# A change to a kernel

A Trainium2 kernel in Tile. Each change is traced through the code before it is run; then its result is given, and at the end why.

## The reference

~~~python
import numpy as np
import jax
import jax.numpy as jnp
def _softmax(x, axis=-1):
    return jax.nn.softmax(x, axis=axis)
def _gelu(x):
    return jax.nn.gelu(x, approximate=True)
def _silu(x):
    return jax.nn.silu(x)
def _sigmoid(x):
    return jax.nn.sigmoid(x)
def _layernorm(x, axis=-1, eps=1e-05):
    m = jnp.mean(x, axis=axis, keepdims=True)
    v = jnp.var(x, axis=axis, keepdims=True)
    return (x - m) / jnp.sqrt(v + eps)
def _scatter_add(tgt, idx, src, axis=0):
    return tgt.at[idx].add(src)
def _segment_sum(src, seg, n):
    return jax.ops.segment_sum(src, seg, n)
kernel_name = 'mk_recurrent_d1_jaxref_r4_273680'
def setup_inputs(seed: int=0):
    np.random.seed(seed)
    _w = jnp.asarray
    def _L0_attn_setup():
        import jax, jax.numpy as jnp
        import numpy as np
        B, S, D, H, DOUT = (4, 512, 256, 4, 256)
        key = jax.random.key(seed)
        ks = jax.random.split(key, 11)
        x = jax.random.normal(ks[0], (B, S, D), dtype=jnp.float32)
        phase = jax.random.normal(ks[1], (H, D), dtype=jnp.float32) * 0.02
        sc = 1.0 / np.sqrt(D)
        Wq = jax.random.normal(ks[2], (D, H * D), dtype=jnp.float32) * sc
        bq = jnp.zeros((H * D,), dtype=jnp.float32)
        Wk = jax.random.normal(ks[3], (D, H * D), dtype=jnp.float32) * sc
        bk = jnp.zeros((H * D,), dtype=jnp.float32)
        Wv = jax.random.normal(ks[4], (D, H * D), dtype=jnp.float32) * sc
        bv = jnp.zeros((H * D,), dtype=jnp.float32)
        Wo = jax.random.normal(ks[5], (H * D, DOUT), dtype=jnp.float32) / np.sqrt(H * D)
        bo = jnp.zeros((DOUT,), dtype=jnp.float32)
        return {'x': x, 'phase': phase, 'Wq': Wq, 'bq': bq, 'Wk': Wk, 'bk': bk, 'Wv': Wv, 'bv': bv, 'Wo': Wo, 'bo': bo}
    _L0_attn_in = _L0_attn_setup()
    def _L0_ffn_setup():
        import jax, jax.numpy as jnp
        import numpy as np
        B, T, D, E, FF, K = (4, 256, 256, 8, 512, 2)
        SINKHORN_ITERS = 3
        def _sinkhorn(log_alpha, iters=SINKHORN_ITERS):
            for _ in range(iters):
                log_alpha = log_alpha - jax.nn.logsumexp(log_alpha, axis=-1, keepdims=True)
                log_alpha = log_alpha - jax.nn.logsumexp(log_alpha, axis=-2, keepdims=True)
            gates = jnp.exp(log_alpha)
            return gates / (jnp.sum(gates, axis=-1, keepdims=True) + 1e-08)
        key = jax.random.key(seed)
        ks = jax.random.split(key, 7)
        scale = 0.02
        return {'x': jax.random.normal(ks[0], (B, T, D), dtype=jnp.float32), 'router_w': jax.random.normal(ks[1], (E, D), dtype=jnp.float32) * scale, 'router_b': jnp.zeros((E,), dtype=jnp.float32), 'temperature': jnp.ones((1,), dtype=jnp.float32) * 0.5, 'wg': jax.random.normal(ks[2], (E, D, FF), dtype=jnp.float32) * scale, 'wp': jax.random.normal(ks[3], (E, D, FF), dtype=jnp.float32) * scale, 'wo': jax.random.normal(ks[4], (E, FF, D), dtype=jnp.float32) * scale}
    _L0_ffn_in = _L0_ffn_setup()
    _d = {'L0_attn_x': _L0_attn_in['x'], 'L0_attn_phase': _L0_attn_in['phase'], 'L0_attn_Wq': _L0_attn_in['Wq'], 'L0_attn_bq': _L0_attn_in['bq'], 'L0_attn_Wk': _L0_attn_in['Wk'], 'L0_attn_bk': _L0_attn_in['bk'], 'L0_attn_Wv': _L0_attn_in['Wv'], 'L0_attn_bv': _L0_attn_in['bv'], 'L0_attn_Wo': _L0_attn_in['Wo'], 'L0_attn_bo': _L0_attn_in['bo'], 'L0_ffn_router_w': _L0_ffn_in['router_w'], 'L0_ffn_router_b': _L0_ffn_in['router_b'], 'L0_ffn_temperature': _L0_ffn_in['temperature'], 'L0_ffn_wg': _L0_ffn_in['wg'], 'L0_ffn_wp': _L0_ffn_in['wp'], 'L0_ffn_wo': _L0_ffn_in['wo']}
    _x0 = _d['L0_attn_x']
    _d['L0_attn_x'] = jax.random.normal(jax.random.fold_in(jax.random.key(seed), 1), (8, 1024, 256), dtype=_x0.dtype)
    del _x0
    return _d
def reference(L0_attn_x, L0_attn_phase, L0_attn_Wq, L0_attn_bq, L0_attn_Wk, L0_attn_bk, L0_attn_Wv, L0_attn_bv, L0_attn_Wo, L0_attn_bo, L0_ffn_router_w, L0_ffn_router_b, L0_ffn_temperature, L0_ffn_wg, L0_ffn_wp, L0_ffn_wo):
    def _L0_attn_ref(x, phase, Wq, bq, Wk, bk, Wv, bv, Wo, bo):
        import jax, jax.numpy as jnp
        import numpy as np
        B, S, D, H, DOUT = (4, 512, 256, 4, 256)
        b, s, d = x.shape
        h = phase.shape[0]
        q = (x @ Wq + bq).reshape(b, s, h, d)
        k = (x @ Wk + bk).reshape(b, s, h, d)
        v = (x @ Wv + bv).reshape(b, s, h, d)
        c, sn = (jnp.cos(phase), jnp.sin(phase))
        qr, qi = (q * c, q * sn)
        kr, ki = (k * c, k * sn)
        scale = 1.0 / np.sqrt(d)
        scores = (jnp.einsum('bshd,bsgd->bshg', qr, kr) + jnp.einsum('bshd,bsgd->bshg', qi, ki)) * scale
        attn = jax.nn.softmax(scores, axis=-1)
        out = jnp.einsum('bshg,bsgd->bshd', attn, v)
        out = jnp.swapaxes(out, 1, 2).reshape(b, s, h * d)
        return out @ Wo + bo
    def _L0_ffn_ref(x, router_w, router_b, temperature, wg, wp, wo):
        import jax, jax.numpy as jnp
        import numpy as np
        B, T, D, E, FF, K = (4, 256, 256, 8, 512, 2)
        SINKHORN_ITERS = 3
        def _sinkhorn(log_alpha, iters=SINKHORN_ITERS):
            for _ in range(iters):
                log_alpha = log_alpha - jax.nn.logsumexp(log_alpha, axis=-1, keepdims=True)
                log_alpha = log_alpha - jax.nn.logsumexp(log_alpha, axis=-2, keepdims=True)
            gates = jnp.exp(log_alpha)
            return gates / (jnp.sum(gates, axis=-1, keepdims=True) + 1e-08)
        temp = jnp.maximum(temperature, 0.1)
        scores = (jnp.einsum('btd,ed->bte', x, router_w) + router_b) / temp
        gates = _sinkhorn(scores)
        topk_vals, topk_idx = jax.lax.top_k(gates, K)
        topk_gates = topk_vals / (jnp.sum(topk_vals, axis=-1, keepdims=True) + 1e-08)
        g = jax.nn.relu(jnp.einsum('btd,edf->btef', x, wg))
        p = jnp.einsum('btd,edf->btef', x, wp)
        all_out = jnp.einsum('btef,efd->bted', g * p, wo)
        gathered = jnp.take_along_axis(all_out, topk_idx[..., None], axis=2)
        expert_out = jnp.sum(gathered * topk_gates[..., None], axis=2)
        return x + expert_out
    x = L0_attn_x
    xn = _layernorm(x, axis=-1)
    s = _L0_attn_ref(xn, L0_attn_phase, L0_attn_Wq, L0_attn_bq, L0_attn_Wk, L0_attn_bk, L0_attn_Wv, L0_attn_bv, L0_attn_Wo, L0_attn_bo)
    g = _silu(_L0_ffn_ref(xn, L0_ffn_router_w, L0_ffn_router_b, L0_ffn_temperature, L0_ffn_wg, L0_ffn_wp, L0_ffn_wo))
    x = x + s * g
    return x
_drawn_inputs = setup_inputs
def setup_inputs(seed=0):
    import zlib
    import numpy as np
    out = dict(_drawn_inputs(seed))
    spreads = {'L0_attn_bq': (0.0, 0.363),
     'L0_attn_bk': (0.0, 0.357),
     'L0_attn_bv': (0.0, 0.1),
     'L0_attn_bo': (0.0, 0.1),
     'L0_ffn_router_b': (0.0, 0.8)}
    factors = {'L0_attn_phase': 8.0,
     'L0_ffn_router_w': 7.379,
     'L0_ffn_wg': 7.833,
     'L0_ffn_wp': 6.482,
     'L0_ffn_wo': 6.469}
    for name, (base, spread) in spreads.items():
        noise = np.random.default_rng([zlib.crc32(name.encode()), seed]).standard_normal(out[name].shape)
        drawn = base * np.exp(spread * noise) if base else spread * noise
        out[name] = jnp.asarray(drawn.astype(out[name].dtype))
    for name, factor in factors.items():
        out[name] = (out[name] * factor).astype(out[name].dtype)
    return out
~~~

## The kernel

This version passes the check below. Parts that the changes do not touch are left out, as marked.

~~~python
import math
from contextlib import ExitStack, nullcontext
import concourse.bass as bass
import concourse.tile as tile
from concourse import bass_isa, mybir
from concourse._compat import with_exitstack
from concourse.masks import make_identity
F32 = mybir.dt.float32
AF = mybir.ActivationFunctionType
ALU = mybir.AluOpType
AX = mybir.AxisListType
PSUM = bass.MemoryType.PSUM
DRAM = bass.MemoryType.DRAM
P = 128
LN_EPS = 1e-05
GATE_EPS = 1e-08
SINKHORN_ITERS = 3
TWO_PI = 2.0 * math.pi
PI2_A = 6.28125
PI2_B = 0.0019350051879882812
PI2_C = TWO_PI - PI2_A - PI2_B
ROUND = 1.5 * 2.0**23
SIN_MAX = 3.1415925
@with_exitstack
def recurrent_kernel(
    ctx: ExitStack,
    tc: tile.TileContext,
# ... lines 28 to 44 left out
):
    nc = tc.nc
    B, S, D = x.shape
    H = phase.shape[0]
    E, _, FF = ffn_g.shape
    HD = H * D
    KD = D // P
    KF = FF // P
    R = HD // D
    J = P // R
    NT = S // P
    T = B * NT
    TB = 4
    HH = H * H
    NL = E + HH
    K = 2
    G = 256
    M = G // P
    N = (K * B * S) // G + E - 1
    pairs = [(h, g) for h in range(H) for g in range(h + 1, H)]
    assert D == KD * P and KD == 2 and R == H and NT % TB == 0
    const = ctx.enter_context(tc.tile_pool(name="const", bufs=1))
    small = ctx.enter_context(tc.tile_pool(name="small", bufs=2))
    att = ctx.enter_context(tc.tile_pool(name="att", bufs=2))
    dram = ctx.enter_context(tc.tile_pool(name="dram", bufs=1, space=DRAM))
    ps_y = ctx.enter_context(tc.tile_pool(name="ps_y", bufs=2, space=PSUM))
    ps_gp = ctx.enter_context(tc.tile_pool(name="ps_gp", bufs=2, space=PSUM))
    ps_out = ctx.enter_context(tc.tile_pool(name="ps_out", bufs=2, space=PSUM))
    ps_tr = ctx.enter_context(tc.tile_pool(name="ps_tr", bufs=2, space=PSUM))
    def by_partition(a):
        return a.rearrange("(t r i) d -> i r t d", r=J, i=R)
    ident = const.tile([P, P], F32, name="ident")
    make_identity(nc, ident)
    ones = const.tile([P, P], F32, name="ones")
    nc.vector.memset(ones, 1.0)
    eps = const.tile([P, 1], F32, name="eps")
    nc.vector.memset(eps, LN_EPS)
    rank = const.tile([P, E], F32, name="rank")
    for e in range(E):
        nc.vector.memset(rank[:, e : e + 1], float(E - e))
    itemp = const.tile([P, 1], F32, name="itemp")
    nc.scalar.dma_start(itemp, temperature.partition_broadcast(P))
    onerow = const.tile([P, J], F32, name="onerow")
    for i in range(R):
        nc.vector.tensor_copy(
            onerow[i * J : (i + 1) * J], ident[i * J : (i + 1) * J, i * J : (i + 1) * J]
        )
    w_qk = const.tile([P, KD, 2, HD], F32, name="w_qk")
    for n, w in enumerate((wq, wk)):
        nc.scalar.dma_start(w_qk[:, :, n, :], w.rearrange("(k p) n -> p k n", p=P))
    mixrow = const.tile([P, len(pairs), D], F32, name="mixrow")
    lin = const.tile([P, KD, NL], F32, name="lin")
    off = const.tile([P, NL], F32, name="off")
    w_vo = const.tile([P, KD, R, H * D], F32, name="w_vo")
    b_vo = const.tile([P, H, D], F32, name="b_vo")
    lg = const.tile([P, T, NL], F32, name="lg")
    weight = const.tile([P, K, T], F32, name="weight")
    place = const.tile([P, K * T], mybir.dt.int32, name="place")
    owner = const.tile([1, N], mybir.dt.int32, name="owner")
    xT_d = dram.tile([B, P, KD, S], F32, name="xT_d")
    xn_d = dram.tile([B, P, NT * D], F32, name="xn_d")
    xs_d = dram.tile([N * G, D], F32, name="xs_d")
    ys_d = dram.tile([N * G, D], F32, name="ys_d")
    s_d = dram.tile([B, S, D], F32, name="s_d")
    def setup_scores(pool):
        rows = pool.tile([4 * H * KD, P], F32, name="rows")
        n8 = H * KD
        for n, v in enumerate((phase.rearrange("h (c p) -> (h c) p", p=P), *(
            a.rearrange("(n p) -> n p", p=P) for a in (bq, bk, bv)
        ))):
            nc.gpsimd.dma_start(rows[n * n8 : (n + 1) * n8], v)
        rw = pool.tile([E, D], F32, name="rw")
        nc.gpsimd.dma_start(rw, router_w)
        nc.gpsimd.dma_start(off[:, :E], router_b.partition_broadcast(P))
        nc.vector.tensor_scalar_max(itemp, itemp, 0.1)
        nc.vector.reciprocal(itemp, itemp)
        pt = ps_tr.tile([P, 512], F32, tag="tr", name="ptr_rows")
        nc.tensor.transpose(pt[:, : 4 * n8], rows, ident[: 4 * n8, : 4 * n8])
        cols = const.tile([P, 4, H, KD], F32, name="cols")
        nc.vector.tensor_copy(cols.rearrange("p a h c -> p (a h c)"), pt[:, : 4 * n8])
        ph, bqT, bkT, bvT = (cols[:, n] for n in range(4))
        pt = ps_tr.tile([P, 512], F32, tag="tr", name="ptr_rw")
# ... lines 127 to 134 left out
        for name, turn in (("cos", 0.25), ("sin", 0.0)):
            n = pool.tile([P, H, KD], F32, name=f"turns_{name}")
            t = pool.tile([P, H, KD], F32, name=f"trig_{name}")
# ... lines 138 to 152 left out
        mix = pool.tile([P, KD, H, H], F32, name="mix")
        mbk = pool.tile([P, KD, H, H], F32, name="mbk")
        mbq = pool.tile([P, KD, H, H], F32, name="mbq")
        mbb = pool.tile([P, KD, H, H], F32, name="mbb")
        tmp = pool.tile([P, H, H], F32, name="mix_tmp")
        def first(a, c):
            return a[:, :, c].unsqueeze(2).to_broadcast([P, H, H])
        def second(a, c):
            return a[:, :, c].unsqueeze(1).to_broadcast([P, H, H])
        for c in range(KD):
# ... lines 163 to 165 left out
        for at in range(0, len(pairs), 2):
            pm = ps_y.tile([P, 512], F32, tag="y", name=f"pm_{at}")
            for n in range(2):
                h, g = pairs[at + n]
                for c in range(KD):
                    diag = pool.tile([P, P], F32, tag="diag", name="diag", bufs=4)
# ... lines 172 to 180 left out
        pl = ps_tr.tile([P, 512], F32, tag="tr", name="pl_off")
        for c in range(KD):
            nc.tensor.matmul(
                pl[:, :HH],
                ones,
                mbb[:, c].rearrange("p h g -> p (h g)"),
                start=(c == 0),
                stop=(c == KD - 1),
            )
        nc.vector.tensor_copy(off[:, E:], pl[:, :HH])
        lk = pool.tile([P, KD, H, H], F32, name="lk")
        for which, m in ((0, mbk), (1, mbq)):
            wT = turned(pool, lambda k, h, which=which: w_qk[:, k, which, h * D : (h + 1) * D],
                        f"wT_{which}")
            pl = ps_tr.tile([P, 512], F32, tag="tr", name=f"pl_lin_{which}")
            for k in range(KD):
                for a in range(H):
                    at = (k * H + a) * H
                    for c in range(KD):
                        nc.tensor.matmul(
                            pl[:, at : at + H],
                            wT[:, a, c, k * P : (k + 1) * P],
                            m[:, c, a] if which == 0 else m[:, c, :, a],
                            start=(c == 0),
                            stop=(c == KD - 1),
                        )
            flat = pl[:, : KD * HH]
            if which == 0:
                nc.vector.tensor_copy(lk.rearrange("p k h g -> p (k h g)"), flat)
            else:
                nc.vector.tensor_tensor(
                    lin[:, :, E:].rearrange("p k (h g) -> p k h g", h=H),
                    lk,
                    flat.rearrange("p (k g h) -> p k h g", k=KD, g=H),
                    ALU.add,
                )
        return bvT
    def turned(pool, part, name):
        wT = pool.tile([P, H, KD, D], F32, name=name)
        for h in range(H):
            pt = ps_tr.tile([P, 512], F32, tag="tr", name=f"ptr_{name}_{h}")
            for c in range(KD):
                for k in range(KD):
                    at = c * D + k * P
                    nc.tensor.transpose(
                        pt[:, at : at + P], part(k, h)[:, c * P : (c + 1) * P], ident
                    )
            copy = nc.scalar.copy if h % 2 else nc.vector.tensor_copy
            copy(wT[:, h].rearrange("p c e -> p (c e)"), pt)
        return wT
    def setup_values(pool, bvT):
        w_v = pool.tile([P, KD, HD], F32, name="w_v")
        nc.scalar.dma_start(w_v, wv.rearrange("(k p) n -> p k n", p=P))
        w_o = pool.tile([P, R * KD, D], F32, name="w_o")
        nc.scalar.dma_start(w_o, wo.rearrange("(k p) n -> p k n", p=P))
        bo_all = pool.tile([P, D], F32, name="bo_all")
        nc.gpsimd.dma_start(bo_all, bo.partition_broadcast(P))
        bvx = pool.tile([P, H, KD, J], F32, name="bvx")
        nc.vector.tensor_copy(bvx, bvT.unsqueeze(3).to_broadcast([P, H, KD, J]))
        wvT = turned(pool, lambda k, h: w_v[:, k, h * D : (h + 1) * D], "wT_v")
        yield
        for i in range(R):
            for k in range(KD):
                for half in range(2):
                    pw = ps_y.tile([P, 512], F32, tag="y", name=f"pw_{i}_{k}_{half}")
                    for gg in range(2):
                        g = half * 2 + gg
                        for c in range(KD):
                            nc.tensor.matmul(
                                pw[:, gg * D : (gg + 1) * D],
                                wvT[:, g, c, k * P : (k + 1) * P],
                                w_o[:, i * KD + c],
                                start=(c == 0),
                                stop=(c == KD - 1),
                            )
                    copy = nc.scalar.copy if half else nc.vector.tensor_copy
                    copy(w_vo[:, k, i, half * 512 : (half + 1) * 512], pw)
                yield
        for half in range(2):
            pb = ps_y.tile([P, 512], F32, tag="y", name=f"pb_vo_{half}")
            for gg in range(2):
                for i in range(R):
                    for c in range(KD):
                        nc.tensor.matmul(
                            pb[i * J : (i + 1) * J, gg * D : (gg + 1) * D],
                            bvx[:, half * 2 + gg, c],
                            w_o[:, i * KD + c],
                            start=(c == 0),
                            stop=(c == KD - 1),
                        )
            for gg in range(2):
                nc.vector.scalar_tensor_tensor(
                    b_vo[:, half * 2 + gg],
                    bo_all,
                    1.0 / R,
                    pb[:, gg * D : (gg + 1) * D],
                    ALU.mult,
                    ALU.add,
                )
        yield
    def prepare(b: int, pool):
        xt = pool.tile([P, NT, D], F32, tag="x", name=f"x_{b}")
        for i in range(R):
            nc.sync.dma_start(xt[i * J : (i + 1) * J], by_partition(x[b])[i])
        xT = pool.tile([P, KD, S], F32, tag="xT", name=f"xT_{b}")
        stats = small.tile([P, NT, 6], F32, tag="stats", name=f"stats_{b}")
        mv = small.tile([P, NT, 2], F32, tag="mv", name=f"mv_{b}")
        rstd = small.tile([P, NT], F32, tag="rstd", name=f"rstd_{b}")
        shift = small.tile([P, NT], F32, tag="shift", name=f"shift_{b}")
        for t in range(NT):
            nc.vector.bn_stats(stats[:, t, :], xt[:, t, :])
            nc.vector.bn_aggr(mv[:, t, :], stats[:, t, :])
        nc.scalar.activation(rstd, mv[:, :, 1], AF.Sqrt, bias=eps)
        nc.vector.reciprocal(rstd, rstd)
        nc.vector.scalar_tensor_tensor(shift, mv[:, :, 0], -1.0, rstd, ALU.mult, ALU.mult)
        yield
        for t in range(NT):
            xn = xt[:, t, :]
            nc.scalar.activation(
                xn, xn, AF.Identity, bias=shift[:, t : t + 1], scale=rstd[:, t : t + 1]
            )
            pt = ps_tr.tile([P, 512], F32, tag="tr", name=f"ptr_x_{b}_{t}")
            for k in range(KD):
                nc.tensor.transpose(pt[:, k * P : (k + 1) * P], xn[:, k * P : (k + 1) * P], ident)
            nc.scalar.copy(
                xT[:, :, t * P : (t + 1) * P], pt[:, : KD * P].rearrange("p (k c) -> p k c", k=KD)
            )
            pl = ps_tr.tile([P, 512], F32, tag="tr", name=f"pl_{b}_{t}")
            for k in range(KD):
                nc.tensor.matmul(
                    pl[:, :NL],
                    xT[:, k, t * P : (t + 1) * P],
                    lin[:, k, :],
                    start=(k == 0),
                    stop=(k == KD - 1),
                )
            nc.vector.tensor_tensor(lg[:, b * NT + t, :], pl[:, :NL], off, ALU.add)
            yield
        nc.sync.dma_start(xn_d[b], xt.rearrange("p t d -> p (t d)"))
        nc.sync.dma_start(xT_d[b], xT)
        yield
    def route(pool, hot):
        full = [P, T, E]
        four = [P, B, NT, E]
        def tmp(shape, name):
            return pool.tile(shape, F32, name=name)
        def per_tile(a):
            return a.unsqueeze(2).to_broadcast(full)
        def by_batch(a):
            return a.rearrange("p (b t) e -> p b t e", b=B)
        def by_expert(a):
            return a.rearrange("p (b t) e -> p b e t", b=B)
        def per_expert(a):
            return a.unsqueeze(2).to_broadcast(four)
        la, ex = tmp(full, "r_la"), tmp(full, "r_ex")
        rm, rs = tmp([P, T], "r_rm"), tmp([P, T], "r_rs")
        cm, cg, cs = tmp([P, B, E], "r_cm"), tmp([P, B, E], "r_cg"), tmp([P, B, E], "r_cs")
        def flat(a):
            return a.rearrange("p b e -> p (b e)")
        nc.vector.tensor_scalar(la, lg[:, :, :E], itemp, None, ALU.mult)
        for _ in range(SINKHORN_ITERS):
            nc.vector.tensor_reduce(rm, la, AX.X, ALU.max)
# ... lines 343 to 390 left out
    def order(pool, hot):
        KT = K * T
        full = [P, E, KT]
        flags = hot.rearrange("p e k t -> p e (k t)")
        before = flags
        step = 1
        spare = [pool.tile(full, F32, name=f"o_run_{n}") for n in range(2)]
# ... lines 398 to 407 left out
        earlier = pool.tile([P, P], F32, name="o_earlier")
# ... lines 409 to 418 left out
        count = pool.tile([P, E], F32, name="o_count")
        nc.vector.tensor_copy(count, before[:, :, KT - 1])
        pc = ps_tr.tile([P, 512], F32, tag="tr", name="pc")
        nc.tensor.matmul(pc[:, :E], earlier, count, start=True, stop=True)
        nc.tensor.matmul(pc[:, E : 2 * E], ones, count, start=True, stop=True)
        tiles = pool.tile([P, 4, E], F32, name="o_tiles")
# ... lines 425 to 436 left out
        col = pool.tile([1, N], F32, name="o_col")
# ... lines 438 to 441 left out
        past = pool.tile([1, N, E], F32, name="o_past")
# ... lines 443 to 450 left out
        base = pool.tile([P, E], F32, name="o_base")
# ... lines 452 to 457 left out
        row = pool.tile([P, KT], F32, name="o_row")
# ... lines 459 to 461 left out
    def scatter(pool):
        for b in range(B):
            xn = pool.tile([P, NT, D], F32, tag="xn", name=f"xn_{b}")
# ... lines 465 to 477 left out
    def score(tile_no: int, xT, t: int, sc):
        qk = att.tile([P, 2, H, D], F32, tag="qk", name=f"qk_{tile_no}")
        flat = qk.rearrange("p n h d -> p (n h d)")
        w = w_qk.rearrange("p k n c -> p k (n c)")
        for c in range(2 * HD // 512):
            cols = slice(c * 512, (c + 1) * 512)
            py = ps_y.tile([P, 512], F32, tag="y", name=f"py_{tile_no}_{c}")
            for k in range(KD):
                nc.tensor.matmul(
                    py,
                    xT[:, k, t * P : (t + 1) * P],
                    w[:, k, cols],
                    start=(k == 0),
                    stop=(k == KD - 1),
                )
            nc.scalar.copy(flat[:, cols], py)
            yield
        def dot(h, g, k):
            junk = att.tile([P, D], F32, tag="junk", name="junk")
            at = h * H + g
            nc.vector.tensor_tensor_reduce(
                junk,
                qk[:, 0, h],
                k,
                1.0 / math.sqrt(D),
                lg[:, tile_no, E + at : E + at + 1],
                ALU.mult,
                ALU.add,
                sc[:, t, at : at + 1],
            )
        for h in range(H):
            dot(h, h, qk[:, 1, h])
        yield
        for n, (h, g) in enumerate(pairs):
            kx = att.tile([P, 2, D], F32, tag="kx", name=f"kx_{tile_no}_{n}", bufs=4)
            nc.gpsimd.tensor_tensor(
                kx,
                qk[:, 1, h : g + 1 : g - h],
                mixrow[:, n : n + 1].to_broadcast([P, 2, D]),
                ALU.mult,
            )
            dot(h, g, kx[:, 1])
            dot(g, h, kx[:, 0])
            if n % 2:
                yield
    def soften(sc):
        a = sc.rearrange("p t (h g) -> p (t h) g", h=H)
        full = [P, TB * H, H]
        m = small.tile([P, TB * H], F32, tag="scm", name="scm")
        nc.vector.tensor_reduce(m, a, AX.X, ALU.max)
        nc.vector.tensor_tensor(a, a, m.unsqueeze(2).to_broadcast(full), ALU.subtract)
        nc.scalar.activation(a, a, AF.Exp)
        yield
        nc.vector.tensor_reduce(m, a, AX.X, ALU.add)
        nc.vector.reciprocal(m, m)
        nc.vector.tensor_tensor(a, a, m.unsqueeze(2).to_broadcast(full), ALU.mult)
        yield
    def value(tile_no: int, xT, t: int, sc, s_out):
        mixer = att.tile([P, H, H, J], F32, tag="mixer", name=f"mixer_{tile_no}")
        full = [P, H, H, J]
        nc.gpsimd.tensor_tensor(
            mixer,
            onerow.unsqueeze(1).unsqueeze(1).to_broadcast(full),
            sc[:, t].rearrange("p (h g) -> p g h", h=H).unsqueeze(3).to_broadcast(full),
            ALU.mult,
        )
        u = att.tile([P, H * D], F32, tag="u", name=f"u_{tile_no}")
        for half in range(2):
            cols = slice(half * 512, (half + 1) * 512)
            pu = ps_tr.tile([P, 512], F32, tag="tr", name=f"pu_{tile_no}_{half}")
            for k in range(KD):
                for i in range(R):
                    at = t * P + i * J
                    nc.tensor.matmul(
                        pu[i * J : (i + 1) * J, :],
# ... lines 553 to 561 left out
        po = ps_out.tile([P, 512], F32, tag="out", name=f"po_s_{tile_no}")
        for g in range(H):
            nc.tensor.matmul(
                po[:, :D],
                mixer[:, g].rearrange("p h r -> p (h r)"),
# ... lines 567 to 569 left out
            )
        nc.scalar.copy(s_out[:, t, :], po[:, :D])
        yield
    def attend(blk: int):
        b, first = blk * TB // NT, blk * TB % NT
        xT = att.tile([P, KD, TB * P], F32, tag="xTa", name=f"xTa_{blk}")
        nc.sync.dma_start(xT, xT_d[b][:, :, first * P : (first + TB) * P])
        sc = small.tile([P, TB, HH], F32, tag="sc", name=f"sc_{blk}")
        for t in range(TB):
            yield score(blk * TB + t, xT, t, sc)
        yield soften(sc)
        def values():
            s_out = att.tile([P, TB, D], F32, tag="s_out", name=f"s_out_{blk}")
            for t in range(TB):
                yield value(blk * TB + t, xT, t, sc, s_out)
            rows = s_d[b].rearrange("(h t r) d -> h r t d", h=H, r=J)
            for h in range(H):
                nc.sync.dma_start(rows[h][:, first : first + TB], s_out[h * J : (h + 1) * J])
        yield values
    def attention():
        late = None
        for blk in range(T // TB):
            parts = attend(blk)
            for t in range(TB):
                yield from next(parts)
                if late is not None:
                    yield from next(late)
            if late is not None:
                next(late, None)
            yield from next(parts)
            late = next(parts)()
        for part in late:
            yield from part
    def expert(n: int):
        with tc.issue_after(issued[-1].ins) if issued else nullcontext():
            own = nc.sync.value_load(owner[:1, n : n + 1], min_val=0, max_val=E - 1)
        wg = wexp.tile([P, KD, FF], F32, tag="wg", name=f"wg_{n}")
        wp = wexp.tile([P, KD, FF], F32, tag="wp", name=f"wp_{n}")
        wd = wexp.tile([P, KF, D], F32, tag="wd", name=f"wd_{n}")
        for dst, src in ((wg, ffn_g), (wp, ffn_p), (wd, ffn_o)):
            issued.append(
                nc.sync.dma_start(
                    dst, src[bass.ds(own, 1)].rearrange("a (k p) f -> p (a k) f", p=P)
                )
            )
        rows = xs_d.rearrange("(n p m) d -> n p m d", p=P, m=M)[n]
        xg = ffn.tile([P, M, D], F32, tag="xg", name=f"xg_{n}")
        nc.sync.dma_start(xg, rows)
        yield
        pt = ps_tr.tile([P, 512], F32, tag="tr", name=f"ptr_g_{n}")
        for k in range(KD):
            for m in range(M):
                at = k * G + m * P
                nc.tensor.transpose(pt[:, at : at + P], xg[:, m, k * P : (k + 1) * P], ident)
        xgT = ffn.tile([P, KD, G], F32, tag="xgT", name=f"xgT_{n}")
        nc.scalar.copy(xgT.rearrange("p k c -> p (k c)"), pt)
        hid = ffn.tile([P, KF, G], F32, tag="hid", name=f"hid_{n}")
        yield
        for ff in range(KF // 2):
            pg = ps_gp.tile([P, 2, G], F32, tag="gp", name="pg")
            pp = ps_gp.tile([P, 2, G], F32, tag="gp", name="pp")
            for dst, w in ((pg, wg), (pp, wp)):
                for f in range(2):
                    at = (ff * 2 + f) * P
                    for k in range(KD):
                        nc.tensor.matmul(
                            dst[:, f],
                            w[:, k, at : at + P],
                            xgT[:, k],
                            start=(k == 0),
                            stop=(k == KD - 1),
                        )
            gr = ffn.tile([P, 2, G], F32, tag="gr", name="gr")
            nc.scalar.activation(gr, pg, AF.Relu)
            nc.vector.tensor_tensor(hid[:, ff * 2 : ff * 2 + 2], pp, gr, ALU.mult)
            yield
        def down():
            po = ps_out.tile([P, M, D], F32, tag="out", name=f"po_{n}")
            for m in range(M):
                for f in range(KF):
                    nc.tensor.matmul(
                        po[:, m],
                        hid[:, f, m * P : (m + 1) * P],
                        wd[:, f],
                        start=(f == 0),
                        stop=(f == KF - 1),
                    )
                yield
            y = ffn.tile([P, M, D], F32, tag="y", name=f"y_{n}")
            nc.scalar.copy(y, po)
            nc.sync.dma_start(ys_d.rearrange("(n p m) d -> n p m d", p=P, m=M)[n], y)
            yield
        late.append(down())
    late, issued = [], []
    def experts():
        for n in range(N):
            yield from expert(n)
            if n > 0:
                yield from late.pop(0)
        yield from late.pop(0)
    def finish(b: int):
        for t in range(NT):
            tile_no = b * NT + t
            rows = slice(t * P, (t + 1) * P)
            z = fin.tile([P, D], F32, tag="z", name=f"z_{tile_no}")
            xt = fin.tile([P, D], F32, tag="xf", name=f"xf_{tile_no}")
            st = fin.tile([P, D], F32, tag="sf", name=f"sf_{tile_no}")
            nc.sync.dma_start(z, xn_d[b][:, t * D : (t + 1) * D])
            for dst, src in ((xt, x[b, rows]), (st, s_d[b][rows])):
                for i in range(R):
                    nc.sync.dma_start(
                        dst[i * J : (i + 1) * J], src.rearrange("(r i) d -> i r d", i=R)[i]
                    )
            for n in range(K):
                y = fin.tile([P, D], F32, tag=f"y{n}", name=f"y{n}_{tile_no}")
                at = n * T + tile_no
                nc.gpsimd.indirect_dma_start(
                    y,
                    None,
                    ys_d,
                    bass.IndirectOffsetOnAxis(ap=place[:, at : at + 1], axis=0),
                )
                nc.vector.scalar_tensor_tensor(
                    z, y, weight[:, n, tile_no : tile_no + 1], z, ALU.mult, ALU.add
                )
            nc.scalar.activation(z, z, AF.Silu)
            nc.gpsimd.tensor_tensor(z, z, st, ALU.mult)
            nc.gpsimd.tensor_tensor(z, z, xt, ALU.add)
            for i in range(R):
                nc.sync.dma_start(
                    out[b, rows].rearrange("(r i) d -> i r d", i=R)[i], z[i * J : (i + 1) * J]
                )
            yield
    def run(gen, n=None):
        done = 0
        while (n is None or done < n) and next(gen, StopIteration) is not StopIteration:
            done += 1
    att_gen = attention()
    with tc.tile_pool(name="prep", bufs=2) as prep:
        with tc.tile_pool(name="setup", bufs=1) as setup:
            bvT = setup_scores(setup)
        run(prepare(0, prep))
        zero = prep.tile([P, M * D], F32, name="zero", bufs=1)
        nc.gpsimd.memset(zero, 0.0)
        nc.gpsimd.dma_start(
            xs_d.rearrange("(n p m) d -> p n (m d)", p=P, m=M),
            zero.unsqueeze(1).to_broadcast([P, N, M * D]),
        )
        with tc.tile_pool(name="setup_v", bufs=1) as setup:
            run(setup_values(setup, bvT))
        for b in range(1, B):
            run(prepare(b, prep))
    with tc.tile_pool(name="routing", bufs=1) as routing, tc.tile_pool(name="rows", bufs=2) as rows:
        hot = routing.tile([P, E, K, T], F32, name="hot")
        for _ in route(routing, hot):
            run(att_gen, 2)
        run(order(routing, hot))
        for _ in scatter(rows):
            run(att_gen, 2)
    wexp = ctx.enter_context(tc.tile_pool(name="wexp", bufs=2))
    ffn = ctx.enter_context(tc.tile_pool(name="ffn", bufs=2))
    for _ in experts():
        run(att_gen, 1)
    fin = ctx.enter_context(tc.tile_pool(name="fin", bufs=2))
    for b in range(B):
        for _ in finish(b):
            run(att_gen, 2)
    run(att_gen)
_INS = [
    "L0_attn_x", "L0_attn_phase", "L0_attn_Wq", "L0_attn_bq", "L0_attn_Wk", "L0_attn_bk",
    "L0_attn_Wv", "L0_attn_bv", "L0_attn_Wo", "L0_attn_bo", "L0_ffn_router_w", "L0_ffn_router_b",
    "L0_ffn_temperature", "L0_ffn_wg", "L0_ffn_wp", "L0_ffn_wo",
]
_OUTS = [((8, 1024, 256), "float32")]
def kernel(**inputs):
# ... lines 745 to 751 left out
    for name in _INS:
        a = _np.ascontiguousarray(inputs[name])
        arrays[f"in_{name}_dram"] = a
        args.append(
            nc.dram_tensor(
                f"in_{name}_dram", a.shape, _mybir.dt.from_np(a.dtype), kind="ExternalInput"
            ).ap()
        )
    for i, (shape, dtype) in enumerate(_OUTS):
        dt = _mybir.dt.from_np(_np.dtype(dtype))
        args.append(nc.dram_tensor(f"out_{i}_dram", shape, dt, kind="ExternalOutput").ap())
# ... lines 763 to 767 left out
~~~

## The check

Each version is built for the chip and then run in the instruction-level simulator with its race detector on. The run must end, and the outputs must be finite and agree with the reference within bounds. A version can fail by a data race, a semaphore race, a deadlock, NaN or inf, wrong values, a read of memory that it has not written, or a refusal by the build. The simulator fills memory that was never written with NaN and refuses most reads of bytes that still belong to an earlier tile. Tile gives a tile its slot at its first write; tiles of one tag take their slots in the order in which the code first writes them, while other ready work may be reordered; a deadlock over slots is found when the kernel is built.

## Change 1, to the kernel above

~~~diff
--- before.py
+++ after.py
@@ -61,8 +61,9 @@
     G = 256
     M = G // P
     N = (K * B * S) // G + E - 1
-    pairs = [(h, g) for h in range(H) for g in range(h + 1, H)]
-    assert D == KD * P and KD == 2 and R == H and NT % TB == 0
+    pairs = [(0, 1), (2, 3), (0, 2), (1, 3), (0, 3), (1, 2)]
+    LW = P // 4
+    assert D == KD * P and KD == 2 and R == H == 4 and NT == 2 * TB and NL <= LW
     const = ctx.enter_context(tc.tile_pool(name="const", bufs=1))
     small = ctx.enter_context(tc.tile_pool(name="small", bufs=2))
     att = ctx.enter_context(tc.tile_pool(name="att", bufs=2))
@@ -93,7 +94,8 @@
     for n, w in enumerate((wq, wk)):
         nc.scalar.dma_start(w_qk[:, :, n, :], w.rearrange("(k p) n -> p k n", p=P))
     mixrow = const.tile([P, len(pairs), D], F32, name="mixrow")
-    lin = const.tile([P, KD, NL], F32, name="lin")
+    lin = const.tile([P, KD, LW], F32, name="lin")
+    nc.vector.memset(lin, 0.0)
     off = const.tile([P, NL], F32, name="off")
     w_vo = const.tile([P, KD, R, H * D], F32, name="w_vo")
     b_vo = const.tile([P, H, D], F32, name="b_vo")
@@ -209,7 +211,7 @@
                 nc.vector.tensor_copy(lk.rearrange("p k h g -> p (k h g)"), flat)
             else:
                 nc.vector.tensor_tensor(
-                    lin[:, :, E:].rearrange("p k (h g) -> p k h g", h=H),
+                    lin[:, :, E:NL].rearrange("p k (h g) -> p k h g", h=H),
                     lk,
                     flat.rearrange("p (k g h) -> p k h g", k=KD, g=H),
                     ALU.add,
@@ -282,7 +284,7 @@
         xt = pool.tile([P, NT, D], F32, tag="x", name=f"x_{b}")
         for i in range(R):
             nc.sync.dma_start(xt[i * J : (i + 1) * J], by_partition(x[b])[i])
-        xT = pool.tile([P, KD, S], F32, tag="xT", name=f"xT_{b}")
+        xT = xT_tiles[b] = pool.tile([P, KD, S], F32, tag="xT", name=f"xT_{b}", bufs=3)
         stats = small.tile([P, NT, 6], F32, tag="stats", name=f"stats_{b}")
         mv = small.tile([P, NT, 2], F32, tag="mv", name=f"mv_{b}")
         rstd = small.tile([P, NT], F32, tag="rstd", name=f"rstd_{b}")
@@ -293,32 +295,46 @@
         nc.scalar.activation(rstd, mv[:, :, 1], AF.Sqrt, bias=eps)
         nc.vector.reciprocal(rstd, rstd)
         nc.vector.scalar_tensor_tensor(shift, mv[:, :, 0], -1.0, rstd, ALU.mult, ALU.mult)
-        yield
-        for t in range(NT):
-            xn = xt[:, t, :]
-            nc.scalar.activation(
-                xn, xn, AF.Identity, bias=shift[:, t : t + 1], scale=rstd[:, t : t + 1]
-            )
-            pt = ps_tr.tile([P, 512], F32, tag="tr", name=f"ptr_x_{b}_{t}")
-            for k in range(KD):
-                nc.tensor.transpose(pt[:, k * P : (k + 1) * P], xn[:, k * P : (k + 1) * P], ident)
-            nc.scalar.copy(
-                xT[:, :, t * P : (t + 1) * P], pt[:, : KD * P].rearrange("p (k c) -> p k c", k=KD)
-            )
-            pl = ps_tr.tile([P, 512], F32, tag="tr", name=f"pl_{b}_{t}")
-            for k in range(KD):
+        for t in range(0, NT, 2):
+            pt = ps_tr.tile([P, KD, 2 * P], F32, tag="tr", name=f"ptr_x_{b}_{t}")
+            for n in range(2):
+                xn = xt[:, t + n, :]
+                nc.scalar.activation(
+                    xn, xn, AF.Identity, bias=shift[:, t + n : t + n + 1],
+                    scale=rstd[:, t + n : t + n + 1],
+                )
+                for k in range(KD):
+                    nc.tensor.transpose(
+                        pt[:, k, n * P : (n + 1) * P], xn[:, k * P : (k + 1) * P], ident
+                    )
+            nc.scalar.copy(xT[:, :, t * P : (t + 2) * P], pt)
+        nc.sync.dma_start(xn_d[b], xt.rearrange("p t d -> p (t d)"))
+        nc.sync.dma_start(xT_d[b], xT)
+    def linear(b: int, pool):
+        pl = ps_gp.tile([P, TB * P], F32, tag="gp", name=f"pl_{b}")
+        for k in range(KD):
+            for j in range(4):
+                half = j % 2 * TB * P
                 nc.tensor.matmul(
-                    pl[:, :NL],
-                    xT[:, k, t * P : (t + 1) * P],
+                    pl[j * LW : (j + 1) * LW, :],
                     lin[:, k, :],
+                    xT_tiles[b + j // 2][:, k, half : half + TB * P],
                     start=(k == 0),
                     stop=(k == KD - 1),
                 )
-            nc.vector.tensor_tensor(lg[:, b * NT + t, :], pl[:, :NL], off, ALU.add)
-            yield
-        nc.sync.dma_start(xn_d[b], xt.rearrange("p t d -> p (t d)"))
-        nc.sync.dma_start(xT_d[b], xT)
-        yield
+        lT = pool.tile([P, TB * P], F32, tag="lT", name=f"lT_{b}", bufs=1)
+        nc.scalar.copy(lT, pl)
+        pt = ps_gp.tile([P, TB, 4, LW], F32, tag="gp", name=f"ptr_l_{b}")
+        for t in range(TB):
+            nc.tensor.transpose(
+                pt[:, t].rearrange("p j c -> p (j c)"), lT[:, t * P : (t + 1) * P], ident
+            )
+        nc.vector.tensor_tensor(
+            lg[:, b * NT : (b + 2) * NT].rearrange("p (j t) c -> p j t c", j=4),
+            pt.rearrange("p t j c -> p j t c")[:, :, :, :NL],
+            off.unsqueeze(1).unsqueeze(1).to_broadcast([P, 4, TB, NL]),
+            ALU.add,
+        )
     def route(pool, hot):
         full = [P, T, E]
         four = [P, B, NT, E]
@@ -508,18 +524,29 @@
         for h in range(H):
             dot(h, h, qk[:, 1, h])
         yield
-        for n, (h, g) in enumerate(pairs):
-            kx = att.tile([P, 2, D], F32, tag="kx", name=f"kx_{tile_no}_{n}", bufs=4)
-            nc.gpsimd.tensor_tensor(
-                kx,
-                qk[:, 1, h : g + 1 : g - h],
-                mixrow[:, n : n + 1].to_broadcast([P, 2, D]),
+        keys = qk[:, 1]
+        by_two = (
+            keys.rearrange("p (a m) d -> p a m d", a=2),
+            keys.rearrange("p (m a) d -> p a m d", a=2),
+            keys[:, 0:4:3].unsqueeze(1),
+            keys[:, 1:3].unsqueeze(1),
+        )
+        at = 0
+        for n, k in enumerate(by_two):
+            w = k.shape[1]
+            kx = att.tile([P, 2, 2, D], F32, tag="kx", name=f"kx_{tile_no}_{n}")
+            nc.vector.tensor_tensor(
+                kx[:, :w],
+                k,
+                mixrow[:, at : at + w].unsqueeze(2).to_broadcast([P, w, 2, D]),
                 ALU.mult,
             )
-            dot(h, g, kx[:, 1])
-            dot(g, h, kx[:, 0])
-            if n % 2:
-                yield
+            for a in range(w):
+                h, g = pairs[at + a]
+                dot(h, g, kx[:, a, 1])
+                dot(g, h, kx[:, a, 0])
+            at += w
+            yield
     def soften(sc):
         a = sc.rearrange("p t (h g) -> p (t h) g", h=H)
         full = [P, TB * H, H]
@@ -585,6 +612,8 @@
             rows = s_d[b].rearrange("(h t r) d -> h r t d", h=H, r=J)
             for h in range(H):
                 nc.sync.dma_start(rows[h][:, first : first + TB], s_out[h * J : (h + 1) * J])
+            if first + TB == NT:
+                attended.add(b)
         yield values
     def attention():
         late = None
@@ -600,6 +629,7 @@
             late = next(parts)()
         for part in late:
             yield from part
+            yield
     def expert(n: int):
         with tc.issue_after(issued[-1].ins) if issued else nullcontext():
             own = nc.sync.value_load(owner[:1, n : n + 1], min_val=0, max_val=E - 1)
@@ -667,21 +697,16 @@
             if n > 0:
                 yield from late.pop(0)
         yield from late.pop(0)
-    def finish(b: int):
-        for t in range(NT):
-            tile_no = b * NT + t
-            rows = slice(t * P, (t + 1) * P)
-            z = fin.tile([P, D], F32, tag="z", name=f"z_{tile_no}")
-            xt = fin.tile([P, D], F32, tag="xf", name=f"xf_{tile_no}")
-            st = fin.tile([P, D], F32, tag="sf", name=f"sf_{tile_no}")
-            nc.sync.dma_start(z, xn_d[b][:, t * D : (t + 1) * D])
-            for dst, src in ((xt, x[b, rows]), (st, s_d[b][rows])):
-                for i in range(R):
-                    nc.sync.dma_start(
-                        dst[i * J : (i + 1) * J], src.rearrange("(r i) d -> i r d", i=R)[i]
-                    )
+    def gate(blk: int):
+        b, first = blk * TB // NT, blk * TB % NT
+        z = z_tiles[blk] = fin.tile([P, TB, D], F32, tag="z", name=f"z_{blk}", bufs=3)
+        nc.sync.dma_start(
+            z.rearrange("p t d -> p (t d)"), xn_d[b][:, first * D : (first + TB) * D]
+        )
+        for t in range(TB):
+            tile_no = blk * TB + t
             for n in range(K):
-                y = fin.tile([P, D], F32, tag=f"y{n}", name=f"y{n}_{tile_no}")
+                y = fin.tile([P, D], F32, tag="yf", name=f"yf_{tile_no}_{n}", bufs=4)
                 at = n * T + tile_no
                 nc.gpsimd.indirect_dma_start(
                     y,
@@ -690,35 +715,47 @@
                     bass.IndirectOffsetOnAxis(ap=place[:, at : at + 1], axis=0),
                 )
                 nc.vector.scalar_tensor_tensor(
-                    z, y, weight[:, n, tile_no : tile_no + 1], z, ALU.mult, ALU.add
+                    z[:, t], y, weight[:, n, tile_no : tile_no + 1], z[:, t], ALU.mult, ALU.add
                 )
-            nc.scalar.activation(z, z, AF.Silu)
-            nc.gpsimd.tensor_tensor(z, z, st, ALU.mult)
-            nc.gpsimd.tensor_tensor(z, z, xt, ALU.add)
+            yield
+        nc.scalar.activation(z, z, AF.Silu)
+        yield
+    def finish(blk: int):
+        b, first = blk * TB // NT, blk * TB % NT
+        assert b in attended
+        tiles = slice(first, first + TB)
+        z = z_tiles[blk]
+        xt = fin.tile([P, TB, D], F32, tag="xf", name=f"xf_{blk}")
+        st = fin.tile([P, TB, D], F32, tag="sf", name=f"sf_{blk}")
+        for dst, src in ((xt, x[b]), (st, s_d[b])):
             for i in range(R):
-                nc.sync.dma_start(
-                    out[b, rows].rearrange("(r i) d -> i r d", i=R)[i], z[i * J : (i + 1) * J]
-                )
-            yield
+                nc.sync.dma_start(dst[i * J : (i + 1) * J], by_partition(src)[i][:, tiles])
+        nc.gpsimd.tensor_tensor(z, z, st, ALU.mult)
+        nc.gpsimd.tensor_tensor(z, z, xt, ALU.add)
+        for i in range(R):
+            nc.sync.dma_start(by_partition(out[b])[i][:, tiles], z[i * J : (i + 1) * J])
     def run(gen, n=None):
         done = 0
         while (n is None or done < n) and next(gen, StopIteration) is not StopIteration:
             done += 1
+    xT_tiles, z_tiles, attended = {}, {}, set()
     att_gen = attention()
     with tc.tile_pool(name="prep", bufs=2) as prep:
         with tc.tile_pool(name="setup", bufs=1) as setup:
             bvT = setup_scores(setup)
-        run(prepare(0, prep))
+        prepare(0, prep)
+        prepare(1, prep)
+        linear(0, prep)
         zero = prep.tile([P, M * D], F32, name="zero", bufs=1)
         nc.gpsimd.memset(zero, 0.0)
-        nc.gpsimd.dma_start(
-            xs_d.rearrange("(n p m) d -> p n (m d)", p=P, m=M),
-            zero.unsqueeze(1).to_broadcast([P, N, M * D]),
-        )
         with tc.tile_pool(name="setup_v", bufs=1) as setup:
             run(setup_values(setup, bvT))
-        for b in range(1, B):
-            run(prepare(b, prep))
+        for b in range(2, B):
+            prepare(b, prep)
+            if b % 2:
+                linear(b - 1, prep)
+        blank = xs_d.rearrange("(n p m) d -> p n (m d)", p=P, m=M)
+        nc.gpsimd.dma_start(blank, zero.unsqueeze(1).to_broadcast([P, N, M * D]))
     with tc.tile_pool(name="routing", bufs=1) as routing, tc.tile_pool(name="rows", bufs=2) as rows:
         hot = routing.tile([P, E, K, T], F32, name="hot")
         for _ in route(routing, hot):
@@ -728,13 +765,18 @@
             run(att_gen, 2)
     wexp = ctx.enter_context(tc.tile_pool(name="wexp", bufs=2))
     ffn = ctx.enter_context(tc.tile_pool(name="ffn", bufs=2))
-    for _ in experts():
-        run(att_gen, 1)
     fin = ctx.enter_context(tc.tile_pool(name="fin", bufs=2))
-    for b in range(B):
-        for _ in finish(b):
+    for n, _ in enumerate(experts()):
+        if n % 5:
+            run(att_gen, 1)
+    for blk in range(T // TB):
+        for _ in gate(blk):
             run(att_gen, 2)
-    run(att_gen)
+        if blk % 2:
+            while blk * TB // NT not in attended:
+                run(att_gen, 1)
+            finish(blk - 1)
+            finish(blk)
 _INS = [
     "L0_attn_x", "L0_attn_phase", "L0_attn_Wq", "L0_attn_bq", "L0_attn_Wk", "L0_attn_bk",
     "L0_attn_Wv", "L0_attn_bv", "L0_attn_Wo", "L0_attn_bo", "L0_ffn_router_w", "L0_ffn_router_b",
~~~

### Trace

**Step 1, inventory.**
- Constants: `pairs` is reordered; `LW = 32`; the asserts are tightened.
- `lin` grows to [P, 2, 32] and gets a memset; its mixed part becomes `lin[:, :, E:NL]`.
- `prepare` is a plain function. Tag `xT` has 3 buffers, and `ptr_x` is [P, 2, 256] per two tiles.
- `linear` is new: two `gp` PSUM tiles, `lT` with one buffer, four column tiles of 32, and a write to `lg` for two batches.
- `score`: `kx` is [P, 2, 2, D] with 2 buffers, its multiply is on the Vector engine, four yields.
- `attended` is filled in `values`; an extra yield is added in `attention`.
- `gate` and `finish` work on four tiles: `z` 3 buffers, `yf` 4, `xf` and `sf` 2.
- Driver: `linear` calls, a later blank DMA, `fin` opened earlier, `n % 5`, and a while loop in place of the final `run(att_gen)`.

**Step 2, asserts and `lin`.** H = 4, J = 32, R = 4, NT = 8 = 2·4, NL = 8 + 16 = 24 ≤ 32, so they hold. Are the columns of `lin` all written? The memset covers 0..31, `E:NL` takes 16 columns, and 24..31 stay 0. The router part lies in lines left out (127 to 134). The memset is traced before setup and Tile orders the overlapping writes.

**Step 3, `prepare`.** For t = 0, n = 0,1 and k = 0,1, the transposes land at `pt[:, k, n*128:]`, filling 512 fp32, one bank. The copy to `xT[:, :, 0:256]` matches [P, 2, 256]. At t = 6 it ends at column 1024. Nothing accumulates, so a transpose clearing the bank's bits costs nothing. Both DRAM stores follow all writes.

**Step 4, `linear` matmuls.** Stationary is [128, 32], moving is [128, 512], and output is `pl[j*32:(j+1)*32]`. Order is k = 0: j = 0..3, then k = 1: j = 0..3, so four groups are open in one bank. Does a `start` of j = 1 spoil j = 0? The Trainium skill's PSUM page confines the clear to the 32-partition quadrants written, and each j has its own quadrant. The same page allows different column tiles in one bank. All use K = 128, so no separate row tiles exist. Closed.

**Step 5, `linear` index map.** j selects batch b + j//2 and half j%2. Column t*128 + c of that half becomes partition c of `pt[:, t, j]`. Destination tile is b*8 + 4j + t. By formula: (b + j//2)*8 + (j%2)*4 + t; j = 3, t = 2 gives b*8 + 14 from both. `lg` viewed as (j t), 4×4×24, matches `pt` permuted and `off` broadcast. Only one input is PSUM. All 128 rows of `lT` are written, since each quadrant's matmul covers 32 rows, so the transpose mixes in no NaN.

**Step 6, slots in prep.** `xT` 0, 1, 2 take three slots. xT_3 reuses xT_0 after `linear(0)`; xT_4 reuses xT_1; xT_5 reuses xT_2 after `linear(2)`; xT_7 reuses xT_4 after `linear(4)`. Each reuse comes after its last reader is traced. `lT` is read by its transposes before the next pair. `gp` has two slots and two tiles per call. The zero tile is written early and its DMA is traced before prep closes; `scatter` comes later, so tracked DRAM writes keep blank first.

**Step 7, `score`.** Pairs by view: `(a m)` gives {0,1},{2,3}; `(m a)` gives {0,2},{1,3}; `0:4:3` gives {0,3}; `1:3` gives {1,2}. These equal `pairs` with `at` = 0, 2, 4, 5. Index m = 0 is h, m = 1 is g, so `dot(h, g, kx[:, a, 1])` is the same product as before. Does `mixrow` follow the new order? The loop takes `h, g = pairs[at + n]`; its store is left out, so that line is not judged. At w = 1 only `kx[:, :1]` is written and only a = 0 is read. Both inputs start at partition 0, legal on the Vector engine. Each `kx` is read fully before the slot two places on is written.

**Step 8, `attended`.** `values` adds b only after the second half's `s_d` DMAs are traced; the first half was stored a block earlier. For interior blocks `next(late, None)` reaches that code; for the last, the `for part in late` loop exhausts it. Could the while loop spin? At exhaustion all b = 0..7 are present. Batch 7 needs exhaustion, so dropping `run(att_gen)` loses nothing. The sets are assigned before `att_gen` first runs.

**Step 9, `gate` and `finish`.** `xn_d[b][:, first*D:(first+4)*D]` is [P, 1024], equal to flat `z`. z_3 reuses z_0, whose `finish(0)` is traced after gate(1); z_4 reuses z_1, z_5 reuses z_2 after `finish(2)`. No slot cycle. `by_partition(src)[i][:, tiles]` is [32, 4, 256] with partition i*32 + r, the layout used for `xt` in `prepare` and for `out`. Blocks 14 and 15 both give b = 7. Every gather from `ys_d` follows all experts in trace order.

**Step 10, space.** Printed bytes per partition, small tiles rounded to 32: const 68,576; small 1,280; att 16,384 + 2,048 + 8,192 + 4,096 + 8,192 + 8,192 + 8,192 = 55,296. With wexp 24,576, ffn 24,576 and fin 12,288 + 4,096 + 8,192 + 8,192 = 32,768, the sum is 207,072 against about 208 KiB: about 5,700 spare. Prep with setup_v: 125,152 + 45,056 + about 26.6 KB, under 200,000. PSUM remains four pools of two banks.

**Step 11, weighing.** No fault was met. The riskiest new access is the four-quadrant accumulation in `pl` with its transpose; `pl[j * LW : (j + 1) * LW, :]` keeps each clear in its own quadrant, and the lin memset keeps padding finite. Remaining doubt is the SBUF margin and the unseen `mixrow` and `lin` lines. The forecast is a pass.

Verdict before the run: it passes the check (chance of passing: 86 in 100).

### Result

The version passed the check.

## Why change 1 passed

A near version produced NaN or inf:

~~~text
NonfiniteError: s_d_120 has 16384 nan elements, 50%
~~~

From that version to this one (the hunks that bear on the fault; one other is left out):

~~~diff
--- before.py
+++ after.py
@@ -613,4 +613,6 @@
             for h in range(H):
                 nc.sync.dma_start(rows[h][:, first : first + TB], s_out[h * J : (h + 1) * J])
+            if first + TB == NT:
+                attended.add(b)
         yield values
     def attention():
@@ -695,16 +698,10 @@
                 yield from late.pop(0)
         yield from late.pop(0)
-    def finish(blk: int):
+    def gate(blk: int):
         b, first = blk * TB // NT, blk * TB % NT
-        tiles = slice(first, first + TB)
-        z = fin.tile([P, TB, D], F32, tag="z", name=f"z_{blk}")
-        xt = fin.tile([P, TB, D], F32, tag="xf", name=f"xf_{blk}")
-        st = fin.tile([P, TB, D], F32, tag="sf", name=f"sf_{blk}")
+        z = z_tiles[blk] = fin.tile([P, TB, D], F32, tag="z", name=f"z_{blk}", bufs=3)
         nc.sync.dma_start(
             z.rearrange("p t d -> p (t d)"), xn_d[b][:, first * D : (first + TB) * D]
         )
-        for dst, src in ((xt, x[b]), (st, s_d[b])):
-            for i in range(R):
-                nc.sync.dma_start(dst[i * J : (i + 1) * J], by_partition(src)[i][:, tiles])
         for t in range(TB):
             tile_no = blk * TB + t
@@ -723,14 +720,24 @@
             yield
         nc.scalar.activation(z, z, AF.Silu)
+        yield
+    def finish(blk: int):
+        b, first = blk * TB // NT, blk * TB % NT
+        assert b in attended
+        tiles = slice(first, first + TB)
+        z = z_tiles[blk]
+        xt = fin.tile([P, TB, D], F32, tag="xf", name=f"xf_{blk}")
+        st = fin.tile([P, TB, D], F32, tag="sf", name=f"sf_{blk}")
+        for dst, src in ((xt, x[b]), (st, s_d[b])):
+            for i in range(R):
+                nc.sync.dma_start(dst[i * J : (i + 1) * J], by_partition(src)[i][:, tiles])
         nc.gpsimd.tensor_tensor(z, z, st, ALU.mult)
         nc.gpsimd.tensor_tensor(z, z, xt, ALU.add)
         for i in range(R):
             nc.sync.dma_start(by_partition(out[b])[i][:, tiles], z[i * J : (i + 1) * J])
-        yield
     def run(gen, n=None):
         done = 0
         while (n is None or done < n) and next(gen, StopIteration) is not StopIteration:
             done += 1
-    xT_tiles = {}
+    xT_tiles, z_tiles, attended = {}, {}, set()
     att_gen = attention()
     with tc.tile_pool(name="prep", bufs=2) as prep:
@@ -764,7 +771,11 @@
             run(att_gen, 1)
     for blk in range(T // TB):
-        for _ in finish(blk):
+        for _ in gate(blk):
             run(att_gen, 2)
-    run(att_gen)
+        if blk % 2:
+            while blk * TB // NT not in attended:
+                run(att_gen, 1)
+            finish(blk - 1)
+            finish(blk)
 _INS = [
     "L0_attn_x", "L0_attn_phase", "L0_attn_Wq", "L0_attn_bq", "L0_attn_Wk", "L0_attn_bk",
~~~

The easiest place to break is the read of `s_d` in `finish`. The code decides it. `values` stores batch rows h·256 + t·32 + r for only four values of t, so one block fills 128 of every 256 rows. `by_partition(src)[i][:, tiles]` reads rows t·128 + r·4 + i, so four tiles cover rows 0..511 or 512..1023, and half of those come from each block. Both blocks of the batch must therefore have been stored, even for the even block.

The near version's `finish(blk)` traced the `s_d` loads at its start, with `run(att_gen, 2)` only pacing attention. Its message, "16384 nan elements, 50%", fits one [32, 4, 256] read of 32768 elements with one block's rows missing. Which block it was is not printed. Tile orders a read after writes already traced; a store traced later cannot feed it.

Here `attended.add(b)` comes after the second block's stores, under `if first + TB == NT`. The driver runs `while blk * TB // NT not in attended` before `finish(blk - 1)` and `finish(blk)`, and `assert b in attended` repeats the condition. The loads moved out of `gate`, whose `xn_d` and `ys_d` reads do not need attention.

The trace in hindsight. The forecast was right. Step 8 decided it: `attended` gains b only after the second half's stores, and the while loop ends for batch 7 as well. The byte sums recount to 207,072 and about 5,700 spare. Step 9 gave the read's layout but did not compare it with the store's, so it never showed why an even block needs both halves; step 11 ranked the PSUM quadrants as riskiest instead. The pass settles the SBUF margin and, for the simulator, the four-quadrant accumulation. Steps 2 and 7 left the router part of `lin` and the `mixrow` store to unseen lines; the agreeing outputs support both. Behaviour on a chip is not run.

To carry over. When a consumer of a DRAM buffer is interleaved with its producer and the two use different row orders, work out which producer blocks fill one read, and check that all their stores are traced before it.
